# A change to a kernel

A Trainium2 kernel in raw Bass. Each change is traced through the code before it is run; then its result is given, and at the end why.

## The inputs

From the reference program:

~~~python
kernel_name = 'mk_cond_seq_d1_seqx_r4_0988b1'
~~~

The reference program's inputs, by name, type and shape:

~~~text
x: float32 [8, 512, 256]
itok_B_6_14: int32 [8]
L0_cond_ln_g: float32 [256]
L0_cond_ln_b: float32 [256]
L0_cond_subj_emb: float32 [32, 64]
L0_cond_hyp_w1: float32 [64, 128]
L0_cond_hyp_b1: float32 [128]
L0_cond_hyp_w2: float32 [128, 128]
L0_cond_hyp_b2: float32 [128]
L0_cond_sty_w1: float32 [128, 64]
L0_cond_sty_b1: float32 [64]
L0_cond_sty_w2: float32 [64, 512]
L0_cond_sty_b2: float32 [512]
L0_cond_router_w: float32 [256, 8]
L0_cond_exp_w1: float32 [8, 256, 1024]
L0_cond_exp_b1: float32 [8, 1024]
L0_cond_exp_w2: float32 [8, 1024, 256]
L0_cond_exp_b2: float32 [8, 256]
~~~

## The kernel

This version passes the check below. Parts that the changes do not touch are left out, as marked.

~~~python
from contextlib import ExitStack
import concourse.bass as bass
from concourse import mybir
F32 = mybir.dt.float32
F16 = mybir.dt.float16
I32 = mybir.dt.int32
ALU = mybir.AluOpType
ACT = mybir.ActivationFunctionType
AX_X = mybir.AxisListType.X
P = 128
B, T, D = 8, 512, 256
E, FF = 8, 1024
NSUBJ, SE, SH = 32, 64, 128
N = B * T
KD = D // P
FC = FF // P
JB = T // P
NJ = N // P
BP = 4
EP = 32
PARTS = ((0, BP * JB), (BP * JB, NJ))
NBLK = E * NJ
NH = NBLK // P
TILES = (2 * N + E * (P - 1)) // P
ROWS = N + P + 8
WSCALE = 64.0
LN_EPS, T_EPS = 1e-5, 1e-8
UNIT = 2 * FF
UNITS = 2 * E
CHUNK = 512
NSLOT = 8
NHG = 4
NQ = UNIT // CHUNK
FIRST = [(0, 0), (0, 2), (0, 1), (0, 3), (1, 0), (1, 1), (1, 2), (1, 3)]
CHUNKS = 2 * E * (UNIT // CHUNK)
# ... lines 36 to 40 left out
P_RW = P_SW2 + 2 * D
P_SUBJ = P_RW + KD * EP
P_END = P_SUBJ + SE
C_ID, C_SLOT, C_NEGT, C_SLOTCOL, C_Q, C_DJ, C_DESC, C_TOK2, C_T1024 = 0, 128, 256, 328, 400, 401, 405, 413, 415
C_KEY = C_T1024 + 72
C_OF = C_KEY + E
C_FIRST = C_OF + NH * E
C_EPS = C_FIRST + NH * E
C_END = C_EPS + 2
def moe_kernel(nc, x, ids, exp_w1, exp_w2, exp_b2, params, consts, consts16, out):
    h_dram = nc.dram_tensor("h_rows", (ROWS, D), F32).ap()
    g_dram = nc.dram_tensor("gate_rows", (ROWS, E), F32).ap()
    x_v = x.rearrange("b (p j) d -> b p (j d)", j=JB)
    out_v = out[0:N, :].rearrange("(b p j) d -> b p (j d)", b=B, j=JB)
    h_v = h_dram[0:N, :].rearrange("(b p j) d -> b p (j d)", b=B, j=JB)
# ... lines 56 to 58 left out
    with ExitStack() as ctx:
        def sb(name, shape, dt=F32):
            return ctx.enter_context(nc.sbuf_tensor(name, shape, dt))
        def sem(name):
            return ctx.enter_context(nc.semaphore(name))
# ... lines 64 to 68 left out
        BT = JB * D
# ... lines 70 to 79 left out
        cst = sb("cst", [P, C_END])
        c16 = sb("c16", [P, 4 * P], F16)
        par_ = sb("par", [P, P_END])
        zero = sb("zero", [P, D])
        hid32 = sb("hid32", [P, 2, FF])
        hidhi = sb("hidhi", [P, 2, FF], F16)
        hidlo = sb("hidlo", [P, 2, FF], F16)
        b2row = sb("b2row", [P, E * D])
        hg = sb("hg", [P, NHG, D])
        gt = sb("gt", [P, NHG, E])
        ysum = sb("ysum", [P, 2, D])
        yout = sb("yout", [P, 2, D])
        hThi = sb("hThi", [P, 2, D], F16)
        hTlo = sb("hTlo", [P, 2, D], F16)
        step16 = sb("step16", [P, 2, NH, P], F16)
        junk = sb("junk", [P, P])
        idi = sb("idi", [NSUBJ, B], I32)
# ... lines 97 to 120 left out
        stcol = sb("stcol", [P, 2 * NH])
        table = sb("table", [P, NH, P + 2], F16)
        rtile = sb("rtile", [P, 2 + 72 + 8], I32)
        etile = sb("etile", [P, 2 + 72 + 8], I32)
        rkf = sb("rkf", [P, 72])
        tok = sb("tok", [P, 72], I32)
        gates = sb("gates", [P, 72])
        rt = sb("rt", [P, 2, 4])
        rj = sb("rj", [P, 2])
        held_ve = sb("held_ve", [1, 1])
        banks = [ctx.enter_context(nc.psum_tensor(f"bank{i}", [P, 512], F32)) for i in range(8)]
        bk_T = banks[0:6]
        bk_log = (banks[6], banks[4])
        bk_small = banks[4]
        bk_warm = (banks[6], banks[0])
        bk_cnt = banks[1]
        bk_pre = banks[2]
        bk_col = banks[3]
        bk_hid = banks[0:2]
        bk_y = banks[2:4]
        bk_g = banks[4]
        bk_tab = banks[6]
        def bk_back(i):
            return banks[5] if i >= BP and i % 2 == 1 else banks[7]
        ident = cst[:, C_ID:C_ID + P]
        slotrow = cst[:, C_SLOT:C_SLOT + P]
# ... lines 147 to 149 left out
        vcol = par_[:, 0:VEC]
# ... lines 151 to 159 left out
        s_b2, s_init, s_zero, s_spare = sem("b2_loaded"), sem("out_initialised"), sem("zeros_ready"), sem("spare_rows_written")
# ... lines 161 to 178 left out
        s_tbl = sem("slot_differences_ready")
        s_step, s_tab, s_tok = sem("slot_steps_ready"), sem("slot_table_done"), sem("slot_tokens_ready")
        s_gh = [sem(f"rows_gathered{i}") for i in range(NHG)]
        s_gg = [sem(f"gates_gathered{i}") for i in range(NHG)]
        s_gt, s_hi, s_lo = sem("tile_transposed"), sem("tile_hi_ready"), sem("tile_lo_ready")
        s_hm, s_relu, s_split = sem("hidden_products"), sem("hidden_relu"), sem("hidden_split")
        s_ym, s_ys, s_yo = sem("y_products"), sem("y_biased"), sem("y_gated")
        s_gate, s_sc = sem("gates_ready"), sem("y_scattered")
        s_dv = sem("vector_tile_chain")
        def expert_numbers(engine, ap):
            return nc.values_load_multi_w_load_instructions(
                ap, engines=[engine.engine], min_val=0, max_val=E - 1,
                skip_runtime_bounds_check_because="ranks and numbers of the E experts")[1]
        w_bytes = [w[:, :].bitcast(mybir.dt.uint8) for w in (whi, wlo)]
        def weights(w, e, at, n):
            if isinstance(e, int):
                return (whi, wlo)[w][:, e * (2 * UNIT) + at:e * (2 * UNIT) + at + n]
            return w_bytes[w][:, bass.ds(e * (4 * UNIT) + 2 * at, 2 * n)].bitcast(F16)
        def chunk_at(i):
            return FIRST[i] if i < len(FIRST) else (i // NQ, i % NQ)
        def chunks_of(t):
            if t < 3:
                return range(4 + 2 * t, 6 + 2 * t)
            return range(7 + t, min(8 + t, CHUNKS))
        block = ctx.enter_context(nc.Block())
        @block.sync
        def _(sp_):
            def load_x(b):
                sp_.dma_start(xs[b], x_v[b]).then_inc(s_x[b], 16)
            for b in range(2):
                load_x(b)
            sp_.dma_start(par_[:, :], params).then_inc(s_par, 16)
            for b in range(2, B):
                load_x(b)
            sp_.dma_start(c16[:, :], consts16).then_inc(s_cst16, 16)
            for b in range(B):
                sp_.dma_start(out_v[b], x_v[b]).then_inc(s_init, 16)
            sp_.dma_start(b2row[:, :], exp_b2.rearrange("e d -> (e d)").partition_broadcast(P)).then_inc(s_b2, 16)
            def store_h(b):
                sp_.wait_ge(s_hrow, 2 * b + 2)
                sp_.dma_start(h_v[b], hrow[b]).then_inc(s_hst, 16)
            for b in range(B):
                store_h(b)
            sp_.wait_ge(s_ord, 1)
            order = expert_numbers(sp_, nei[0:1, 2, :])
            def load_chunk(i):
                u, q = chunk_at(i)
                e = order[u // 2]
                if u % 2 == 0:
                    src = w1_v[bass.ds(e, 1)][:, :, q // 2:q // 2 + 1, q % 2 * CHUNK:(q % 2 + 1) * CHUNK]
                else:
                    src = w2_v[bass.ds(e, 1)][:, :, 2 * q:2 * q + 2, :]
                src = src.rearrange("a p k f -> (a p) k f")
                sp_.dma_start(stage[:, i % NSLOT, :].rearrange("p (a n) -> p a n", a=src.shape[1]), src).then_inc(s_w[i % NSLOT], 16)
            for i in range(4):
                load_chunk(i)
            sp_.wait_ge(s_gh[0], 16)
            for i in range(4, 8):
                load_chunk(i)
            for i in range(8, CHUNKS):
                sp_.wait_ge(s_wlo, i - 3)
                load_chunk(i)
        @block.gpsimd
        def _(gp):
            gp.memset(zero[:, :], 0.0).then_inc(s_zero, 1)
            def normalise(b):
                gp.wait_ge(s_nrm, b // 2 + 1)
                for j in range(JB):
                    at = b * JB + j
                    ins = gp.tensor_scalar(xs[b][:, j * D:(j + 1) * D], xs[b][:, j * D:(j + 1) * D],
                                           lnv[:, 1, at:at + 1], lnv[:, 2, at:at + 1], ALU.mult, ALU.add)
                ins.then_inc(s_xn, 1)
            for b in range(B):
                normalise(b)
            def combine(part, j0, j1):
                n = j1 - j0
                ex3, exr3, comb3 = (a[:, j0 * E:j1 * E].rearrange("p (j e) -> p j e", e=E) for a in (ex, exr, comb))
                chosen3 = selh[:, :].rearrange("p (e j) -> p j e", e=E)[:, j0:j1, :]
                gp.wait_ge(s_exp, part + 1)
                gp.wait_ge(s_rec, part + 1)
                gp.tensor_tensor(exr3, ex3, m8[:, 5, j0:j1].unsqueeze(2).broadcast_to([P, n, E]), ALU.mult).then_inc(s_gp, 1)
                gp.wait_ge(s_gp, part + 1)
                gp.wait_ge(s_sel, part + 1)
                gp.tensor_tensor(comb3, exr3, chosen3, ALU.mult).then_inc(s_comb, 1)
            for part in range(2):
                combine(part, *PARTS[part])
            def gather(t):
                gp.wait_ge(s_tok, t + 1)
                if t >= NHG:
                    gp.wait_ge(s_gate, t - NHG + 1)
                gp.indirect_dma_start(out=hg[:, t % NHG, :], out_offset=None, in_=h_dram,
                                      in_offset=bass.IndirectOffsetOnAxis(ap=tok[:, t:t + 1], axis=0)).then_inc(s_gh[t % NHG], 16)
            def gather_gates(t):
                gp.wait_ge(s_tok, t + 1)
                if t >= NHG:
                    gp.wait_ge(s_gate, t - NHG + 1)
                gp.indirect_dma_start(out=gt[:, t % NHG, :], out_offset=None, in_=g_dram,
                                      in_offset=bass.IndirectOffsetOnAxis(ap=tok[:, t:t + 1], axis=0)).then_inc(s_gg[t % NHG], 16)
            def scatter(t):
                if t > 0:
                    gp.wait_ge(s_sc, t * 16)
                gp.wait_ge(s_yo, t + 1)
                gp.indirect_dma_start(out=out, out_offset=bass.IndirectOffsetOnAxis(ap=tok[:, t:t + 1], axis=0),
                                      in_=yout[:, t % 2, :], in_offset=None, compute_op=ALU.add).then_inc(s_sc, 16)
            gp.wait_ge(s_zero, 1)
            gp.wait_ge(s_spare, 16 * 6)
            gp.wait_ge(s_hst, 16 * B)
            for t in range(3):
                gather(t)
            gp.wait_ge(s_combst, 16)
            for t in range(2):
                gather_gates(t)
            gp.wait_ge(s_init, 16 * B)
            for t in range(TILES + 2):
                if t >= 2:
                    scatter(t - 2)
                if t + 2 < TILES:
                    gather_gates(t + 2)
                if t + 3 < TILES:
                    gather(t + 3)
            gp.wait_ge(s_sc, 16 * TILES)
        @block.scalar
        def _(act):
            act.dma_start(cst[:, :], consts).then_inc(s_cst, 16)
            act.dma_start(idi[:, :], ids.partition_broadcast(NSUBJ)).then_inc(s_ids, 16)
            act.wait_ge(s_cst, 16)
# ... lines 305 to 312 left out
            S = nc.scalar.activation
            def deviation(i):
                act.wait_ge(s_lnv, i + 1)
                at = slice(2 * i * JB, (2 * i + 2) * JB)
                S(lnv[:, 0, at], mv[:, at, 1], ACT.Sqrt, bias=cst[:, C_EPS:C_EPS + 1]).then_inc(s_sd, 1)
            def time_deviation(i):
                act.wait_ge(s_tst, i + 1)
                for k in range(KD):
                    at = slice(2 * i * KD + k, (2 * i + 2) * KD, KD)
                    ins = S(tnv[:, 7, at], tmv[:, at, 1], ACT.Sqrt, bias=cst[:, C_EPS + 1:C_EPS + 2], scale=g2[:, k:k + 1])
                ins.then_inc(s_tsd, 1)
            act.wait_ge(s_par, 16)
            act.wait_ge(s_cst, 16)
            act.wait_ge(s_sty_pe, 1)
            S(sT[0:SE, 0, :], bk_small[0:SE, 0:B], ACT.Copy).then_inc(s_sty_a, 1)
            deviation(0)
            act.wait_ge(s_sty_pe, 2)
            S(sT[:, 1, :], bk_small[:, B:2 * B], ACT.Relu, bias=vcol[:, V_HB1:V_HB1 + 1]).then_inc(s_sty_a, 1)
            act.wait_ge(s_sty_pe, 3)
            S(sT[:, 2, :], bk_small[:, 2 * B:3 * B], ACT.Identity, bias=vcol[:, V_HB2:V_HB2 + 1]).then_inc(s_sty_a, 1)
            act.wait_ge(s_sty_pe, 4)
            S(sT[0:SH // 2, 3, :], bk_small[0:SH // 2, 3 * B:4 * B], ACT.Relu, bias=vcol[0:SH // 2, V_SB1:V_SB1 + 1]).then_inc(s_sty_a, 1)
            deviation(1)
            act.wait_ge(s_sty_pe, 5)
            for c in range(4):
                dst = (gam, bet)[c // 2][:, :].rearrange("p (b k) -> p k b", k=KD)[:, c % 2, :]
                S(dst, bk_small[:, (4 + c) * B:(5 + c) * B], ACT.Identity, bias=vcol[:, V_SB2 + c:V_SB2 + c + 1]).then_inc(s_sty_a, 1)
            act.wait_ge(s_sty_v, 1)
            S(sp[:, 1, :], sp[:, 0, :], ACT.Exp).then_inc(s_exp1, 1)
# ... lines 342 to 344 left out
            def modulate(b):
                act.wait_ge(s_tr, 2 * b + 2)
                act.wait_ge(s_mc, b // 2 + 1)
                for k in range(KD):
                    at = b * KD + k
                    S(hT[b][:, k * T:(k + 1) * T], bk_T[at % 6][:, :], ACT.Identity, bias=hB[:, at:at + 1], scale=hA[:, at:at + 1]).then_inc(s_h2, 1)
            def half_rows(b, g):
                act.wait_ge(s_back, 2 * b + g + 1)
                S(hrow[b][:, g * 512:(g + 1) * 512], bk_back(2 * b + g)[:, :], ACT.Copy).then_inc(s_hrow, 1)
            def copy_logits(part):
                act.wait_ge(s_lgt, BP * (part + 1))
                S(lgT[part], bk_log[part][:, 0:T], ACT.Copy).then_inc(s_lgs, 1)
            def router_exp(part, j0, j1):
                act.wait_ge(s_m2, part + 1)
                S(m8[:, 4, j0:j1], m8[:, 2, j0:j1], ACT.Exp)
                S(ex[:, j0 * E:j1 * E], d1[:, j0 * E:j1 * E], ACT.Exp).then_inc(s_exp, 1)
# ... lines 361 to 391 left out
            def w_hi(i):
                u, q = chunk_at(i)
                act.wait_ge(s_w[i % NSLOT], 16 * (i // NSLOT + 1))
                S(whi[:, u * UNIT + q * CHUNK:u * UNIT + (q + 1) * CHUNK], stage[:, i % NSLOT, :], ACT.Copy, scale=WSCALE).then_inc(s_whi, 1)
            def relu(t, par, half, e):
                act.wait_ge(s_hm, 2 * t + half + 1)
                for c in range(4 * half, 4 * half + 4):
                    ins = S(hid32[:, par, c * P:(c + 1) * P], bk_hid[half][:, (c - 4 * half) * P:(c - 4 * half + 1) * P],
                            ACT.Relu, bias=vcol[:, bass.ds(e * FC + c, 1)], scale=1.0 / WSCALE)
                ins.then_inc(s_relu, 1)
            def tile_hi(t, par):
                act.wait_ge(s_gt, t + 1)
                S(hThi[:, par, :], bk_g[:, 0:D], ACT.Copy).then_inc(s_hi, 1)
            def gate_y(t, par):
                act.wait_ge(s_ys, t + 1)
                if t >= 2:
                    act.wait_ge(s_sc, t * 16 - 16)
                S(yout[:, par, :], ysum[:, par, :], ACT.Copy, scale=gates[:, t:t + 1]).then_inc(s_yo, 1)
            act.wait_ge(s_ord, 1)
            first = expert_numbers(act, nei[0:1, 2, 0:1])
            for i in range(4):
                w_hi(i)
            tile_hi(0, 0)
            es = [first[0]] * 6
            for t in range(TILES):
                if t >= 8 and t % 4 == 0:
                    if t == 8:
                        act.wait_ge(s_et, 1)
                    es = expert_numbers(act, etile[0:1, t:t + 6])
                relu(t, t % 2, 0, es[2 + t % 4])
                if t + 1 < TILES:
                    tile_hi(t + 1, 1 - t % 2)
                if t >= 2:
                    gate_y(t - 2, t % 2)
                for i in chunks_of(t):
                    w_hi(i)
                relu(t, t % 2, 1, es[2 + t % 4])
            for t in range(TILES, TILES + 2):
                gate_y(t - 2, t % 2)
        @block.tensor
        def _(pe):
            MM = nc.tensor.matmul
            zero16 = zero[:, :].bitcast(F16)
            def warm(n, bank=0):
                for _ in range(n):
                    MM(bk_warm[bank][:, 256:512], zero16[:, 0:P], zero16[:, 0:256], start=True, stop=True)
            def transposes(b, k):
                if k == 0:
                    pe.wait_ge(s_xn, b + 1)
                at = b * KD + k
                if at >= 6:
                    pe.wait_ge(s_h2, at - 5)
                for j in range(JB):
                    ins = nc.tensor.transpose(bk_T[at % 6][:, j * P:(j + 1) * P], xs[b][:, j * D + k * P:j * D + (k + 1) * P], ident)
                ins.then_inc(s_tr, 1)
            def logits(b0, b1):
                pe.wait_ge(s_h2, min(2 * b1, 14))
                if b1 == B:
                    pe.wait_ge(s_h2v, KD)
                for k in range(KD):
                    for b in range(b0, b1):
                        i = b % BP
                        ins = MM(bk_log[b // BP][EP * i:EP * i + EP, 0:T], rw[:, k * EP:(k + 1) * EP], hT[b][:, k * T:(k + 1) * T],
                                 start=(k == 0), stop=(k == KD - 1), tile_position=(0, EP * i))
                        if k == KD - 1:
                            ins.then_inc(s_lgt, 1)
            def logits_of_tokens(part):
                pe.wait_ge(s_lgs, part + 1)
                for j in range(JB):
                    ins = nc.tensor.transpose(bk_log[part][:, j * P:(j + 1) * P], lgT[part][:, j * P:(j + 1) * P], ident)
                ins.then_inc(s_log, 1)
# ... lines 463 to 482 left out
            pe.wait_ge(s_hot, 1)
            MM(bk_small[0:SE, 0:B], subj, onehot[:, 1, :], start=True, stop=True).then_inc(s_sty_pe, 1)
            warm(3)
            pe.wait_ge(s_sty_a, 1)
            MM(bk_small[:, B:2 * B], hw1, sT[0:SE, 0, :], start=True, stop=True).then_inc(s_sty_pe, 1)
            warm(3)
            pe.wait_ge(s_sty_a, 2)
            MM(bk_small[:, 2 * B:3 * B], hw2, sT[:, 1, :], start=True, stop=True).then_inc(s_sty_pe, 1)
            warm(3)
            pe.wait_ge(s_sty_a, 3)
            MM(bk_small[0:SH // 2, 3 * B:4 * B], sw1, sT[:, 2, :], start=True, stop=True).then_inc(s_sty_pe, 1)
            warm(3)
            pe.wait_ge(s_sty_a, 4)
# ... lines 496 to 536 left out
            pe.wait_ge(s_sel, 2)
            MM(bk_cnt[:, 0:NBLK], ones16, selh[:, :], start=True, stop=True).then_inc(s_cnt, 1)
            for h in range(NH):
                ins = MM(bk_col[:, h:h + 1], selh[:, h * P:(h + 1) * P], ones16[:, 0:1], start=True, stop=True)
# ... lines 541 to 553 left out
            def slot_table(t, par):
                if t == 0:
                    pe.wait_ge(s_tbl, 1)
                pe.wait_ge(s_step, t + 1)
                if t > 0:
                    pe.wait_ge(s_tok, t)
                for h in range(NH):
                    ins = MM(bk_tab[:, 0:P + 2], step16[:, par, h, :], table[:, h, :], start=(h == 0), stop=(h == NH - 1))
                ins.then_inc(s_tab, 1)
            def tile_transpose(t):
                pe.wait_ge(s_gh[t % NHG], 16 * (t // NHG + 1))
                for k in range(KD):
                    ins = nc.tensor.transpose(bk_g[:, k * P:(k + 1) * P], hg[:, t % NHG, k * P:(k + 1) * P], ident)
                ins.then_inc(s_gt, 1)
            def products(half, t, e, ty, e_y):
                yhalf = 1 - half
                if t is not None:
                    par = t % 2
                    if half == 0:
                        pe.wait_ge(s_lo, t + 1)
                    if t == 0:
                        pe.wait_ge(s_wlo, 2 + 2 * half)
                    elif t % 8 == 0 and half == 0 and t < 8 * E:
                        pe.wait_ge(s_wlo, NQ * (t // 4 + 1))
                    if t > 0:
                        pe.wait_ge(s_relu, 2 * t + half - 1)
                if ty is not None:
                    par_y = ty % 2
                    pe.wait_ge(s_split, 2 * ty + yhalf + 1)
                    if ty == 0:
                        pe.wait_ge(s_wlo, NQ + 2 + 2 * yhalf)
                    elif ty % 8 == 0 and yhalf == 0 and ty < 8 * E:
                        pe.wait_ge(s_wlo, NQ * (ty // 4 + 2))
                for i in range(4):
                    lhs, rhs = {}, {}
                    if t is not None:
                        c = 4 * half + i
                        lhs = {(w, k): weights(w, e, k * FF + c * P, P) for w in range(2) for k in range(KD)}
                    if ty is not None:
                        c = 4 * yhalf + i
                        rhs = {w: weights(w, e_y, UNIT + c * D, D) for w in range(2)}
                    if not isinstance(e, int):
                        for a in lhs.values():
                            pe.lower_ap(a, for_matmul_weights=True)
                    if not isinstance(e_y, int):
                        for a in rhs.values():
                            pe.lower_ap(a)
                    if t is not None:
                        o = bk_hid[half][:, i * P:(i + 1) * P]
                        n = 0
                        for w, halves in ((0, (hThi, hTlo)), (1, (hThi,))):
                            for k in range(KD):
                                for h in halves:
                                    hid_ins = MM(o, lhs[w, k], h[:, par, k * P:(k + 1) * P], start=(n == 0), stop=(n == 3 * KD - 1))
                                    n += 1
                    if ty is not None:
                        c = 4 * yhalf + i
                        n = 3 * c
                        for h, ws in ((hidhi, (0, 1)), (hidlo, (0,))):
                            for w in ws:
                                y_ins = MM(bk_y[par_y][:, 0:D], h[:, par_y, c * P:(c + 1) * P], rhs[w], start=(n == 0), stop=(n == 3 * FC - 1))
                                n += 1
                if t is not None:
                    hid_ins.then_inc(s_hm, 1)
                if ty is not None:
                    y_ins.then_inc(s_ym, 1)
            warm(5, 1)
            slot_table(0, 0)
            warm(6, 1)
            slot_table(1, 1)
            warm(6, 1)
            slot_table(2, 0)
            warm(6, 1)
            warm(12, 1)
            tile_transpose(0)
            es = [0] * 10
            for t in range(TILES + 1):
                def tile(u):
                    return u if 0 <= u < TILES else None
                if t >= 8 and t % 8 == 0:
                    if t == 8:
                        pe.wait_ge(s_et, 1)
                    es = expert_numbers(pe, rtile[0:1, t:t + 10])
# ... lines 637 to 639 left out
                    tile_transpose(t + 1)
                if 2 <= t < TILES - 3:
                    slot_table(t + 3, (t + 3) % 2)
                products(1, tile(t), e0, tile(t - 1), e1)
                if t < 2:
                    slot_table(t + 3, (t + 3) % 2)
            products(0, None, 0, TILES - 1, es[TILES % 8 + 1])
        @block.vector
        def _(ve):
            links = [0]
            def mark(ins):
                links[0] += 1
                ins.then_inc(s_v, 1)
                return links[0]
            def link(ins):
                ve.wait_ge(s_v, mark(ins))
            V = nc.vector
            g_k, b_k = vcol[:, V_LNG:V_LNG + KD], vcol[:, V_LNB:V_LNB + KD]
            g_bk, b_bk = (a.unsqueeze(1).broadcast_to([P, 2, KD]) for a in (g_k, b_k))
            def stats(b, j0=0, j1=JB):
                if j0 == 0:
                    ve.wait_ge(s_x[b], 16)
                for j in range(j0, j1):
                    ins = V.bn_stats(bns[:, b * JB + j, :], xs[b][:, j * D:(j + 1) * D])
                return mark(ins)
            def moments(i, done):
                ve.wait_ge(s_v, done)
                ve.memset(held_ve[:, :], 0.0)
                for at in range(2 * i * JB, (2 * i + 2) * JB):
                    ins = V.bn_aggr(mv[:, at, :], bns[:, at, :])
                ins.then_inc(s_lnv, 1)
            def inverse(i):
                at = slice(2 * i * JB, (2 * i + 2) * JB)
                ve.wait_ge(s_sd, i + 1)
                return mark(V.reciprocal(lnv[:, 1, at], lnv[:, 0, at]))
            def shift(i, done):
                at = slice(2 * i * JB, (2 * i + 2) * JB)
                ve.wait_ge(s_v, done)
                V.scalar_tensor_tensor(out=lnv[:, 2, at], in0=mv[:, at, 0], scalar=-1.0, in1=lnv[:, 1, at],
                                       op0=ALU.mult, op1=ALU.mult).then_inc(s_nrm, 1)
            def time_stats(b, k):
                ve.wait_ge(s_tr, b * KD + k + 1)
                return mark(V.bn_stats(tns[:, b * KD + k, :], bk_T[(b * KD + k) % 6][:, :]))
            def time_moments(i, done):
                ve.wait_ge(s_v, done)
                ve.memset(held_ve[:, :], 0.0)
                for at in range(2 * i * KD, (2 * i + 2) * KD):
                    ins = V.bn_aggr(tmv[:, at, :], tns[:, at, :])
                ins.then_inc(s_tst, 1)
            def cols(r, i):
                return tnv[:, r, 2 * i * KD:(2 * i + 2) * KD]
            def pairs(a):
                return a.rearrange("p (b k) -> p b k", k=KD)
            def mean_gained(i):
                ve.wait_ge(s_tst, i + 1)
                return mark(V.tensor_tensor(pairs(cols(1, i)), pairs(tmv[:, 2 * i * KD:(2 * i + 2) * KD, 0]), g_bk, ALU.mult))
            def mean_of_h(i, done):
                ve.wait_ge(s_v, done)
                return mark(V.tensor_tensor(pairs(cols(3, i)), pairs(cols(1, i)), b_bk, ALU.add))
            def less_mean(i, done):
                ve.wait_ge(s_v, done)
                return mark(V.tensor_tensor(pairs(cols(5, i)), b_bk, pairs(cols(3, i)), ALU.subtract))
            def less_mean_gam(i, done):
                ve.wait_ge(s_v, done)
                return mark(V.tensor_tensor(cols(6, i), cols(5, i), gam[:, 2 * i * KD:(2 * i + 2) * KD], ALU.mult))
            def time_inverse(i):
                ve.wait_ge(s_tsd, i + 1)
                return mark(V.reciprocal(cols(4, i), cols(7, i)))
            def scales(i, done):
                ve.wait_ge(s_v, done)
                V.tensor_tensor(hA[:, 2 * i * KD:(2 * i + 2) * KD], cols(4, i), gg[:, 2 * i * KD:(2 * i + 2) * KD], ALU.mult)
                return mark(V.tensor_tensor(cols(0, i), cols(4, i), cols(6, i), ALU.mult))
            def shifts(i, done):
                at = slice(2 * i * KD, (2 * i + 2) * KD)
                ve.wait_ge(s_v, done)
                V.tensor_tensor(hB[:, at], cols(0, i), bet[:, at], ALU.add).then_inc(s_mc, 1)
            def modulate(b):
                ve.wait_ge(s_tr, 2 * b + 2)
                ve.wait_ge(s_mc, b // 2 + 1)
                for k in range(KD):
                    at = b * KD + k
                    V.tensor_scalar(hT[b][:, k * T:(k + 1) * T], bk_T[at % 6][:, :], hA[:, at:at + 1], hB[:, at:at + 1],
                                    ALU.mult, ALU.add).then_inc(s_h2v, 1)
            def by_token(a, part):
                j0, j1 = PARTS[part]
                return a[:, j0 * E:j1 * E].rearrange("p (j e) -> p j e", e=E)
            def by_expert(a, part):
                j0, j1 = PARTS[part]
                return a[:, j0 * E:j1 * E].rearrange("p (j e) -> p e j", e=E)
            def of_tokens(i, part):
                j0, j1 = PARTS[part]
                return m8[:, i, j0:j1]
            def over(i, part):
                return of_tokens(i, part).unsqueeze(2).broadcast_to([P, BP * JB, E])
            desc_b = desc.unsqueeze(1).broadcast_to([P, BP * JB, E])
            def part_logits(part):
                return bk_log[part][:, 0:T].rearrange("p (j b e) -> p b j e", b=BP, e=EP)[:, :, :, 0:E]
            def largest(part):
                ve.wait_ge(s_log, part + 1)
                return mark(V.tensor_reduce(of_tokens(0, part).rearrange("p (b j) -> p b j", b=BP), part_logits(part), AX_X, ALU.max))
            def less_largest(part, done):
                ve.wait_ge(s_v, done)
                m04 = of_tokens(0, part).rearrange("p (b j) -> p b j", b=BP)
                j0, j1 = PARTS[part]
                V.tensor_tensor(d1[:, j0 * E:j1 * E].rearrange("p (b j e) -> p b j e", b=BP, e=E), part_logits(part),
                                m04.unsqueeze(3).broadcast_to([P, BP, JB, E]), ALU.subtract).then_inc(s_d, 1)
            def at_largest(part):
                ve.wait_ge(s_d, part + 1)
                return mark(V.scalar_tensor_tensor(out=by_token(tm, part), in0=by_token(d1, part), scalar=0.0, in1=desc_b,
                                                   op0=ALU.is_ge, op1=ALU.mult))
            def first_at(i, a, part, done):
                ve.wait_ge(s_v, done)
                return mark(V.tensor_reduce(of_tokens(i, part), by_token(a, part), AX_X, ALU.max))
            def first_chosen(part, done):
                ve.wait_ge(s_v, done)
                return mark(V.tensor_tensor(by_token(oh1, part), desc_b, over(1, part), ALU.is_equal))
            def others(part, done):
                ve.wait_ge(s_v, done)
                return mark(V.scalar_tensor_tensor(out=by_token(d2, part), in0=by_token(oh1, part), scalar=-3e38,
                                                   in1=by_token(d1, part), op0=ALU.mult, op1=ALU.add))
            def second_largest(part, done):
                ve.wait_ge(s_v, done)
                V.tensor_reduce(of_tokens(2, part), by_token(d2, part), AX_X, ALU.max).then_inc(s_m2, 1)
            def at_second(part):
                ve.wait_ge(s_m2, part + 1)
                return mark(V.tensor_tensor(by_token(tm, part), by_token(d2, part), over(2, part), ALU.is_ge))
            def second_numbers(part, done):
                ve.wait_ge(s_v, done)
                return mark(V.tensor_tensor(by_token(d2, part), by_token(tm, part), desc_b, ALU.mult))
            def second_chosen(part, done):
                ve.wait_ge(s_v, done)
                return mark(V.tensor_tensor(by_token(tm, part), desc_b, over(3, part), ALU.is_equal))
            def both_chosen(part, done):
                j0, j1 = PARTS[part]
                ve.wait_ge(s_v, done)
                V.tensor_tensor(selh[:, :].rearrange("p (e j) -> p e j", e=E)[:, :, j0:j1], by_expert(tm, part), by_expert(oh1, part),
                                ALU.add).then_inc(s_sel, 1)
            def two_sum(part):
                ve.wait_ge(s_exp, part + 1)
                return mark(V.tensor_scalar(of_tokens(4, part), of_tokens(4, part), 1.0, None, ALU.add))
            def reciprocal(part, done):
                ve.wait_ge(s_v, done)
                V.reciprocal(of_tokens(5, part), of_tokens(4, part)).then_inc(s_rec, 1)
# ... lines 783 to 787 left out
            ve.wait_ge(s_v, n)
            V.tensor_scalar(onehot[:, 1, :], onehot[:, 0, :], cst[0:NSUBJ, C_Q:C_Q + 1], None, ALU.is_equal).then_inc(s_hot, 1)
            moments(0, stats(1, 1, 4))
            V.tensor_copy(table[:, :, P:P + 2], cst[:, C_DJ:C_DJ + 2 * NH].rearrange("p (h c) -> p h c", h=NH))
# ... lines 792 to 889 left out
            def by_row(a):
                return a.unsqueeze(2).broadcast_to([P, E, E])
            def by_column(a):
                return a.unsqueeze(1).broadcast_to([P, E, E])
# ... lines 894 to 933 left out
            ve.wait_ge(s_v, n)
            V.tensor_tensor(dsel3[:, :, 0], sel3[:, :, 0], gap, ALU.subtract).then_inc(s_ds, 1)
            ve.wait_ge(s_col, 1)
            ve.wait_ge(s_v, n_of)
# ... lines 938 to 941 left out
            def slot_steps(t, par):
                for h in range(NH):
                    ins = V.tensor_scalar(step16[:, par, h, :], slotrow, stcol[:, h:h + 1], cst[:, C_NEGT + t:C_NEGT + t + 1],
                                          ALU.subtract, ALU.is_ge)
                ins.then_inc(s_step, 1)
# ... lines 947 to 959 left out
            def tokens_compare(t):
                ve.wait_ge(s_tab, t + 1)
                V.tensor_scalar(junk[:, :], bk_tab[:, 0:P], cst[:, C_SLOTCOL + t:C_SLOTCOL + t + 1], None, ALU.is_le).then_inc(s_dv, 1)
                V.tensor_tensor_reduce(rj[:, :], bk_tab[:, P:P + 2], cst[:, C_TOK2:C_TOK2 + 2], 1.0, float((B - 1) * T + JB - 1),
                                       ALU.mult, ALU.add, rt[:, t % 2, 1:2]).then_inc(s_dv, 1)
            def tokens_count(par, done):
                ve.wait_ge(s_dv, done)
                V.tensor_reduce(rt[:, par, 0:1], junk[:, :], AX_X, ALU.add).then_inc(s_dv, 1)
            def tokens_place(par, done):
                ve.wait_ge(s_dv, done)
                V.tensor_scalar(rt[:, par, 2:3], rt[:, par, 0:1], float(P), qcol, ALU.is_ge, ALU.mult)
                V.scalar_tensor_tensor(out=rt[:, par, 3:4], in0=rt[:, par, 0:1], scalar=float(JB), in1=rt[:, par, 1:2],
                                       op0=ALU.mult, op1=ALU.add).then_inc(s_dv, 1)
            def tokens_index(t, par, done):
                ve.wait_ge(s_dv, done)
                V.tensor_tensor(tok[:, t:t + 1], rt[:, par, 2:3], rt[:, par, 3:4], ALU.add).then_inc(s_tok, 1)
            def gate(t, e):
                ve.wait_ge(s_gg[t % NHG], 16 * (t // NHG + 1))
                V.tensor_copy(gates[:, t:t + 1], gt[:, t % NHG, bass.ds(e, 1)]).then_inc(s_gate, 1)
            def w_lo(i):
                u, q = chunk_at(i)
                at = slice(u * UNIT + q * CHUNK, u * UNIT + (q + 1) * CHUNK)
                ve.wait_ge(s_whi, i + 1)
                V.scalar_tensor_tensor(out=wlo[:, at], in0=stage[:, i % NSLOT, :], scalar=WSCALE, in1=whi[:, at],
                                       op0=ALU.mult, op1=ALU.subtract).then_inc(s_wlo, 1)
            def tile_lo(t, par):
                ve.wait_ge(s_hi, t + 1)
                V.tensor_tensor(hTlo[:, par, :], bk_g[:, 0:D], hThi[:, par, :], ALU.subtract).then_inc(s_lo, 1)
            def split_hi(t, par, half):
                ve.wait_ge(s_relu, 2 * t + half + 1)
                a, b = half * 512, half * 512 + 512
                V.tensor_copy(hidhi[:, par, a:b], hid32[:, par, a:b]).then_inc(s_dv, 1)
            def split_lo(par, half, done):
                a, b = half * 512, half * 512 + 512
                ve.wait_ge(s_dv, done)
                V.tensor_tensor(hidlo[:, par, a:b], hid32[:, par, a:b], hidhi[:, par, a:b], ALU.subtract).then_inc(s_split, 1)
            def bias_y(t, par, e):
                ve.wait_ge(s_ym, 2 * t + 2)
                V.scalar_tensor_tensor(out=ysum[:, par, :], in0=bk_y[par][:, 0:D], scalar=1.0 / WSCALE,
                                       in1=b2row[:, bass.ds(e * D, D)], op0=ALU.mult, op1=ALU.add).then_inc(s_ys, 1)
            ge3 = ge.rearrange("p (t e) -> p t e", e=E)
            def rank_starts():
                link(V.tensor_scalar(nei[:, 6, :], keys, float(E * (P - 1)), None, ALU.add))
                link(V.tensor_single_scalar(nei[:, 7, :], nei[:, 6, :], -E * P, ALU.bitwise_and))
                link(V.tensor_copy(ne[:, 4, :], nei[:, 7, :]))
                link(V.tensor_tensor_scan(ne[:, 8, :], zero[:, 0:E], ne[:, 4, :], 0.0, ALU.add, ALU.add))
                V.tensor_copy(ne[:, 10, :], nei[:, 2, :])
                link(V.tensor_tensor(ne[:, 9, :], ne[:, 8, :], ne[:, 4, :], ALU.subtract))
                V.tensor_copy(ne[:, 11, 0:1], ne[:, 10, 0:1])
                link(V.tensor_tensor(ne[:, 11, 1:E], ne[:, 10, 1:E], ne[:, 10, 0:E - 1], ALU.subtract))
            def ranks_begun():
                t1024 = cst[:, C_T1024:C_T1024 + 72].unsqueeze(2).broadcast_to([P, 72, E])
                V.tensor_tensor(ge3, t1024, ne[:, 9, :].unsqueeze(1).broadcast_to([P, 72, E]), ALU.is_ge).then_inc(s_rk, 1)
            def rank_of_tiles():
                ve.wait_ge(s_rk, 1)
                V.tensor_reduce(rkf[:, :], ge3, AX_X, ALU.add).then_inc(s_rk, 1)
            def expert_steps():
                ve.wait_ge(s_rk, 2)
                V.tensor_scalar(rtile[:, 2:74], rkf[:, :], -1.0, None, ALU.add)
                V.tensor_tensor(ge3, ge3, ne[:, 11, :].unsqueeze(1).broadcast_to([P, 72, E]), ALU.mult).then_inc(s_rk, 1)
            def expert_of_tiles():
                ve.wait_ge(s_rk, 3)
                V.tensor_reduce(rkf[:, :], ge3, AX_X, ALU.add).then_inc(s_rk, 1)
            def tile_experts():
                ve.wait_ge(s_rk, 4)
                V.tensor_copy(etile[:, 2:74], rkf[:, :]).then_inc(s_et, 1)
            def lookup(t, at):
                tokens_compare(t)
                tokens_count(t % 2, at + 2)
                tokens_place(t % 2, at + 3)
                tokens_index(t, t % 2, at + 4)
                return at + 4
# ... lines 1032 to 1037 left out
            slot_steps(4, 0)
            w_lo(0)
            w_lo(1)
            tile_lo(0, 0)
            for i in range(2, 4):
                w_lo(i)
            ve.wait_ge(s_b2, 16)
            es = [first[0]] * 6
            for t in range(TILES):
                if t >= 8 and t % 4 == 0:
                    if t == 8:
                        ve.wait_ge(s_et, 1)
                    es = expert_numbers(ve, etile[0:1, t:t + 6])
                par, other = t % 2, 1 - t % 2
                tokens = 2 <= t < TILES - 3
                if t >= 2:
                    bias_y(t - 2, par, es[t % 4])
                split_hi(t, par, 0)
                if tokens:
                    tokens_compare(t + 3)
                if t + 1 < TILES:
                    tile_lo(t + 1, other)
                if t < 2:
# ... lines 1061 to 1089 left out
                    rank_of_tiles()
                if t == 5:
                    expert_steps()
                if t == 6:
                    expert_of_tiles()
                    tile_experts()
            bias_y(TILES - 2, 1, es[2 + (TILES - 2) % 4])
            bias_y(TILES - 1, 0, es[2 + (TILES - 1) % 4])
def constants():
    import numpy as np
    c = np.zeros((P, C_END), np.float32)
    q = np.arange(P)
    c[:, C_ID:C_ID + P] = np.eye(P)
    c[:, C_SLOT:C_SLOT + P] = q
    t = np.arange(72)
    c[:, C_NEGT:C_NEGT + 72] = -P * t
    c[:, C_SLOTCOL:C_SLOTCOL + 72] = P * t + q[:, None]
    c[:, C_Q] = q
    pair = np.arange(NBLK)
    for i, v in enumerate((pair % NJ // JB, pair % JB)):
        step = np.diff(v, prepend=v[-1])
        for h in range(NH):
            c[:, C_DJ + 2 * h + i] = step[h * P:(h + 1) * P]
    c[:, C_DESC:C_DESC + E] = E - np.arange(E)
    c[:, C_TOK2] = T
    c[:, C_TOK2 + 1] = 1
    c[:, C_T1024:C_T1024 + 72] = E * P * t
    c[:, C_KEY:C_KEY + E] = E - 1 - np.arange(E)
    for h in range(NH):
        of = (h * P + q) // NJ
        c[q, C_OF + h * E + of] = 1 / E
        first = q % NJ == 0
        c[q[first], C_FIRST + h * E + of[first]] = 1
    c[:, C_EPS], c[:, C_EPS + 1] = LN_EPS, T_EPS
    c16 = np.zeros((P, 4 * P), np.float16)
    c16[:, 0:P] = q[:, None] <= q
    c16[:, P:2 * P] = 1
    same = q[:, None] // NJ == q // NJ
    c16[:, 2 * P:3 * P] = same & (q[:, None] < q)
    c16[:, 3 * P:4 * P] = same & (q[:, None] == q - 1)
    return c, c16
# ... lines 1131 to 1133 left out
    def put(at, m):
        p[:m.shape[0], at:at + m.shape[1]] = m
    def down(v):
        return v.reshape(-1, min(P, v.size)).T
    put(0, down(a["exp_b1"]))
    for at, n in ((V_LNG, "ln_g"), (V_LNB, "ln_b"), (V_HB1, "hyp_b1"), (V_HB2, "hyp_b2"), (V_SB1, "sty_b1"), (V_SB2, "sty_b2"),
                  ):
        put(at, down(a[n]))
    for at, n in ((P_HW1, "hyp_w1"), (P_HW2, "hyp_w2"), (P_SW1, "sty_w1"), (P_SW2, "sty_w2"), (P_SUBJ, "subj_emb")):
# ... lines 1143 to 1146 left out
def kernel(**inputs):
# ... lines 1148 to 1155 left out
    for name in ("x", "itok_B_6_14", "exp_w1", "exp_w2", "exp_b2", "params", "consts", "consts16"):
        arrays[f"in_{name}"] = a[name]
        args.append(nc.dram_tensor(f"in_{name}", a[name].shape, mybir.dt.from_np(a[name].dtype), kind="ExternalInput").ap())
    args.append(nc.dram_tensor("out_rows", (ROWS, D), F32, kind="ExternalOutput").ap())
# ... lines 1160 to 1163 left out
~~~

## The check

Each version is built for the chip and then run in the instruction-level simulator with its race detector on. The run must end, and the outputs must be finite and agree with the reference within bounds. A version can fail by a data race, a semaphore race, a deadlock, NaN or inf, wrong values, a read of memory that it has not written, or a refusal by the build. The simulator fills memory that was never written with NaN and refuses most reads of bytes that still belong to an earlier tile.

## Change 1, to the kernel above

~~~diff
--- before.py
+++ after.py
@@ -46,7 +46,8 @@
 C_OF = C_KEY + E
 C_FIRST = C_OF + NH * E
 C_EPS = C_FIRST + NH * E
-C_END = C_EPS + 2
+C_ONE = C_EPS + 2
+C_END = C_ONE + 2
 def moe_kernel(nc, x, ids, exp_w1, exp_w2, exp_b2, params, consts, consts16, out):
     h_dram = nc.dram_tensor("h_rows", (ROWS, D), F32).ap()
     g_dram = nc.dram_tensor("gate_rows", (ROWS, E), F32).ap()
@@ -87,7 +88,7 @@
         b2row = sb("b2row", [P, E * D])
         hg = sb("hg", [P, NHG, D])
         gt = sb("gt", [P, NHG, E])
-        ysum = sb("ysum", [P, 2, D])
+        gb2 = sb("gb2", [P, 2, D])
         yout = sb("yout", [P, 2, D])
         hThi = sb("hThi", [P, 2, D], F16)
         hTlo = sb("hTlo", [P, 2, D], F16)
@@ -124,7 +125,7 @@
         etile = sb("etile", [P, 2 + 72 + 8], I32)
         rkf = sb("rkf", [P, 72])
         tok = sb("tok", [P, 72], I32)
-        gates = sb("gates", [P, 72])
+        gates = sb("gates", [P, 72, 2])
         rt = sb("rt", [P, 2, 4])
         rj = sb("rj", [P, 2])
         held_ve = sb("held_ve", [1, 1])
@@ -182,7 +183,7 @@
         s_gg = [sem(f"gates_gathered{i}") for i in range(NHG)]
         s_gt, s_hi, s_lo = sem("tile_transposed"), sem("tile_hi_ready"), sem("tile_lo_ready")
         s_hm, s_relu, s_split = sem("hidden_products"), sem("hidden_relu"), sem("hidden_split")
-        s_ym, s_ys, s_yo = sem("y_products"), sem("y_biased"), sem("y_gated")
+        s_ym, s_ys, s_yo = sem("y_products"), sem("gated_bias"), sem("y_gated")
         s_gate, s_sc = sem("gates_ready"), sem("y_scattered")
         s_dv = sem("vector_tile_chain")
         def expert_numbers(engine, ap):
@@ -399,19 +400,27 @@
                     ins = S(hid32[:, par, c * P:(c + 1) * P], bk_hid[half][:, (c - 4 * half) * P:(c - 4 * half + 1) * P],
                             ACT.Relu, bias=vcol[:, bass.ds(e * FC + c, 1)], scale=1.0 / WSCALE)
                 ins.then_inc(s_relu, 1)
+            def relu_last(t, par, e):
+                for pair in range(2):
+                    act.wait_ge(s_hm, 2 * t + 2 + pair)
+                    for c in range(4 + 2 * pair, 6 + 2 * pair):
+                        ins = S(hid32[:, par, c * P:(c + 1) * P], bk_hid[1][:, (c - 4) * P:(c - 3) * P],
+                                ACT.Relu, bias=vcol[:, bass.ds(e * FC + c, 1)], scale=1.0 / WSCALE)
+                    ins.then_inc(s_relu, 1)
             def tile_hi(t, par):
                 act.wait_ge(s_gt, t + 1)
                 S(hThi[:, par, :], bk_g[:, 0:D], ACT.Copy).then_inc(s_hi, 1)
-            def gate_y(t, par):
-                act.wait_ge(s_ys, t + 1)
+            def gated_bias(t, par, e):
+                act.wait_ge(s_gate, t + 1)
                 if t >= 2:
-                    act.wait_ge(s_sc, t * 16 - 16)
-                S(yout[:, par, :], ysum[:, par, :], ACT.Copy, scale=gates[:, t:t + 1]).then_inc(s_yo, 1)
+                    act.wait_ge(s_yo, t - 1)
+                S(gb2[:, par, :], b2row[:, bass.ds(e * D, D)], ACT.Copy, scale=gates[:, t, 0:1]).then_inc(s_ys, 1)
             act.wait_ge(s_ord, 1)
             first = expert_numbers(act, nei[0:1, 2, 0:1])
             for i in range(4):
                 w_hi(i)
             tile_hi(0, 0)
+            act.wait_ge(s_b2, 16)
             es = [first[0]] * 6
             for t in range(TILES):
                 if t >= 8 and t % 4 == 0:
@@ -421,13 +430,15 @@
                 relu(t, t % 2, 0, es[2 + t % 4])
                 if t + 1 < TILES:
                     tile_hi(t + 1, 1 - t % 2)
-                if t >= 2:
-                    gate_y(t - 2, t % 2)
+                if t >= 1:
+                    gated_bias(t - 1, 1 - t % 2, es[1 + t % 4])
                 for i in chunks_of(t):
                     w_hi(i)
-                relu(t, t % 2, 1, es[2 + t % 4])
-            for t in range(TILES, TILES + 2):
-                gate_y(t - 2, t % 2)
+                if t < TILES - 1:
+                    relu(t, t % 2, 1, es[2 + t % 4])
+            e = es[2 + (TILES - 1) % 4]
+            gated_bias(TILES - 1, (TILES - 1) % 2, e)
+            relu_last(TILES - 1, (TILES - 1) % 2, e)
         @block.tensor
         def _(pe):
             MM = nc.tensor.matmul
@@ -565,8 +576,9 @@
                 for k in range(KD):
                     ins = nc.tensor.transpose(bk_g[:, k * P:(k + 1) * P], hg[:, t % NHG, k * P:(k + 1) * P], ident)
                 ins.then_inc(s_gt, 1)
-            def products(half, t, e, ty, e_y):
-                yhalf = 1 - half
+            def products(half, t, e, ty, e_y, yhalf=None, last=False):
+                if yhalf is None:
+                    yhalf = 1 - half
                 if t is not None:
                     par = t % 2
                     if half == 0:
@@ -586,6 +598,11 @@
                         pe.wait_ge(s_wlo, NQ * (ty // 4 + 2))
                 for i in range(4):
                     lhs, rhs = {}, {}
+                    if last and i == 2:
+                        if t is not None:
+                            hid_ins.then_inc(s_hm, 1)
+                        else:
+                            pe.wait_ge(s_split, 2 * ty + 3)
                     if t is not None:
                         c = 4 * half + i
                         lhs = {(w, k): weights(w, e, k * FF + c * P, P) for w in range(2) for k in range(KD)}
@@ -627,7 +644,7 @@
             warm(12, 1)
             tile_transpose(0)
             es = [0] * 10
-            for t in range(TILES + 1):
+            for t in range(TILES - 1):
                 def tile(u):
                     return u if 0 <= u < TILES else None
                 if t >= 8 and t % 8 == 0:
@@ -643,7 +660,14 @@
                 products(1, tile(t), e0, tile(t - 1), e1)
                 if t < 2:
                     slot_table(t + 3, (t + 3) % 2)
-            products(0, None, 0, TILES - 1, es[TILES % 8 + 1])
+            t = TILES - 1
+            e2, e1, e0 = es[t % 8], es[t % 8 + 1], es[t % 8 + 2]
+            products(0, None, e0, t - 2, e2, yhalf=1)
+            products(0, t, e0, t - 1, e1, yhalf=0)
+            products(0, None, e0, t - 1, e1, yhalf=1)
+            products(1, t, e0, None, e0, last=True)
+            products(0, None, e0, t, e0, yhalf=0)
+            products(0, None, e0, t, e0, yhalf=1, last=True)
         @block.vector
         def _(ve):
             links = [0]
@@ -975,7 +999,8 @@
                 V.tensor_tensor(tok[:, t:t + 1], rt[:, par, 2:3], rt[:, par, 3:4], ALU.add).then_inc(s_tok, 1)
             def gate(t, e):
                 ve.wait_ge(s_gg[t % NHG], 16 * (t // NHG + 1))
-                V.tensor_copy(gates[:, t:t + 1], gt[:, t % NHG, bass.ds(e, 1)]).then_inc(s_gate, 1)
+                V.tensor_tensor(gates[:, t, :], gt[:, t % NHG, bass.ds(e, 1)].broadcast_to([P, 2]),
+                                cst[:, C_ONE:C_ONE + 2], ALU.mult).then_inc(s_gate, 1)
             def w_lo(i):
                 u, q = chunk_at(i)
                 at = slice(u * UNIT + q * CHUNK, u * UNIT + (q + 1) * CHUNK)
@@ -993,10 +1018,19 @@
                 a, b = half * 512, half * 512 + 512
                 ve.wait_ge(s_dv, done)
                 V.tensor_tensor(hidlo[:, par, a:b], hid32[:, par, a:b], hidhi[:, par, a:b], ALU.subtract).then_inc(s_split, 1)
-            def bias_y(t, par, e):
+            def split_last(t, par, pair, done):
+                a, b = 512 + pair * 256, 768 + pair * 256
+                ve.wait_ge(s_relu, 2 * t + 2 + pair)
+                V.tensor_copy(hidhi[:, par, a:b], hid32[:, par, a:b]).then_inc(s_dv, 1)
+                ve.wait_ge(s_dv, done)
+                V.tensor_tensor(hidlo[:, par, a:b], hid32[:, par, a:b], hidhi[:, par, a:b], ALU.subtract).then_inc(s_split, 1)
+            def gate_y(t, par):
                 ve.wait_ge(s_ym, 2 * t + 2)
-                V.scalar_tensor_tensor(out=ysum[:, par, :], in0=bk_y[par][:, 0:D], scalar=1.0 / WSCALE,
-                                       in1=b2row[:, bass.ds(e * D, D)], op0=ALU.mult, op1=ALU.add).then_inc(s_ys, 1)
+                ve.wait_ge(s_ys, t + 1)
+                if t >= 2:
+                    ve.wait_ge(s_sc, t * 16 - 16)
+                V.scalar_tensor_tensor(out=yout[:, par, :], in0=bk_y[par][:, 0:D], scalar=gates[:, t, 1:2],
+                                       in1=gb2[:, par, :], op0=ALU.mult, op1=ALU.add).then_inc(s_yo, 1)
             ge3 = ge.rearrange("p (t e) -> p t e", e=E)
             def rank_starts():
                 link(V.tensor_scalar(nei[:, 6, :], keys, float(E * (P - 1)), None, ALU.add))
@@ -1041,9 +1075,8 @@
             tile_lo(0, 0)
             for i in range(2, 4):
                 w_lo(i)
-            ve.wait_ge(s_b2, 16)
             es = [first[0]] * 6
-            for t in range(TILES):
+            for t in range(TILES - 1):
                 if t >= 8 and t % 4 == 0:
                     if t == 8:
                         ve.wait_ge(s_et, 1)
@@ -1051,7 +1084,7 @@
                 par, other = t % 2, 1 - t % 2
                 tokens = 2 <= t < TILES - 3
                 if t >= 2:
-                    bias_y(t - 2, par, es[t % 4])
+                    gate_y(t - 2, par)
                 split_hi(t, par, 0)
                 if tokens:
                     tokens_compare(t + 3)
@@ -1093,8 +1126,15 @@
                 if t == 6:
                     expert_of_tiles()
                     tile_experts()
-            bias_y(TILES - 2, 1, es[2 + (TILES - 2) % 4])
-            bias_y(TILES - 1, 0, es[2 + (TILES - 1) % 4])
+            t, par = TILES - 1, (TILES - 1) % 2
+            gate_y(t - 2, par)
+            split_hi(t, par, 0)
+            split_lo(par, 0, at + 1)
+            gate(t, es[2 + t % 4])
+            gate_y(t - 1, 1 - par)
+            split_last(t, par, 0, at + 2)
+            split_last(t, par, 1, at + 3)
+            gate_y(t, par)
 def constants():
     import numpy as np
     c = np.zeros((P, C_END), np.float32)
@@ -1121,6 +1161,7 @@
         first = q % NJ == 0
         c[q[first], C_FIRST + h * E + of[first]] = 1
     c[:, C_EPS], c[:, C_EPS + 1] = LN_EPS, T_EPS
+    c[:, C_ONE], c[:, C_ONE + 1] = 1.0, 1.0 / WSCALE
     c16 = np.zeros((P, 4 * P), np.float16)
     c16[:, 0:P] = q[:, None] <= q
     c16[:, P:2 * P] = 1
~~~

### Trace

1. The diff in order:
- Constants: C_ONE adds two cst columns.
- Buffers: `ysum` becomes `gb2` [P,2,D], and `gates` becomes [P,72,2].
- Scalar engine: `relu_last` waits on s_hm in two steps and reads bk_hid[1] (banks[1]) in pairs. `gated_bias` writes gb2 and increments s_ys. `act.wait_ge(s_b2, 16)` moves here, and the loop tail changes.
- Tensor engine: `products` gets `yhalf` and `last`, with a mid-loop s_hm increment or s_split wait. The loop ends at TILES-1, followed by six explicit calls.
- Vector engine: `gate` writes two columns. `split_last` is new. `gate_y` reads bk_y, gates and gb2, writes yout and increments s_yo. The tail is explicit.
- `constants()` fills the new columns.

2. Sizes. TILES = (8192 + 1016) // 128 = 71, so the last tile is t = 70 with par 0. The growth is 8 B for cst and 288 B for gates per partition, and gb2 is as large as ysum was. C_END widens the tile and the numpy array together. The two columns receive 1.0 and 1/64, so they are written before use.

3. Arithmetic. Before, the result was gate * (y/64 + b2). Now gb2 = gate * b2 and yout = y * (gate/64) + gb2, with `gates[:, t, 1:2]` = gate/64. These are equal up to rounding. `gate` reads a [P,1] column broadcast to two and a [P,2] constant, both in SBUF. `gate_y` has one PSUM tensor input, bk_y, and one SBUF tensor input, which is legal.

4. Who protects b2row now? Its only reader is `gated_bias` on the scalar engine, after `act.wait_ge(s_b2, 16)`. The removed vector wait has no reader left behind it.

5. gb2 hand-off. At tile 0 `gated_bias` waits s_gate >= 1 and raises s_ys to 1, and `gate_y(0)` waits s_ys >= 1. At tile 2 it overwrites slot 0 after s_yo >= 1, which is the completion of `gate_y(0)`. At tile 70 it waits s_yo >= 69, which is `gate_y(68)`. Reads and writes of gb2 are closed in both directions.

6. Could those waits form a cycle? In scalar trip t, `gated_bias(t-1)` needs s_gate >= t and s_yo >= t-2. The latter is `gate_y(t-3)`, issued in vector trip t-1. The loop's `gate` call is partly left out, but the printed tail places `gate(t)` inside trip t. At the tail, `gated_bias(70)` needs `gate(70)`, which follows `gate_y(68)`, `split_hi(70,0)` and `split_lo`. Those need relu(70, half 0), already issued. `gate_y(69)` needs s_ys >= 70 from `gated_bias(69)`, issued before `gated_bias(70)`. No cycle appears.

7. yout reuse. `gate_y(t)` waits s_sc >= 16(t-1), which is the full completion of scatter(t-2). Each scatter waits for the previous one, so no mixed increments satisfy it.

8. Tensor tail, expert numbers. At t = 64, es comes from rtile[64:74], so tile u sits at index u-62. For t = 70, es[6], es[7] and es[8] are tiles 68, 69 and 70. On the scalar side, the load at t = 68 puts tile 70 at index 4 = 2 + 70 % 4 and tile 69 at 3. Both match.

9. Tensor tail, y products. The loop ends with tile 68's yhalf 0. The tail runs 68 half 1 (s_split >= 138), 69 half 0 (139), 69 half 1 (140), 70 half 0 (141) and 70 half 1 (142, then `2 * ty + 3` = 143 at i == 2). `split_last` raises 142 and 143 after columns 512:768 and 768:1024, which are chunks 4,5 and 6,7. s_ym reaches 138, 140 and 142, as `gate_y` expects. The starting value of `at` is left out, so only the relative s_dv steps can be checked: +1, +2, +3 match three increments.

10. y banks. Tile 70 writes banks[2] only after s_split >= 141, and that split follows `gate_y(68)`, the reader of banks[2]. While `gate_y(69)` reads banks[3], the tensor engine writes banks[1] or banks[2]. These are different banks.

11. Tensor tail, hidden products. `products(0, 70, ...)` raises s_hm to 141. `products(1, 70, e0, None, e0, last=True)` first waits s_relu >= 140, so relu(69, half 1) has finished reading banks[1]. Chunks i = 0 and 1 write banks[1][:, 0:256]. At i == 2, `hid_ins.then_inc(s_hm, 1)` attaches to the last matmul of i = 1, giving 142. After i = 3 it becomes 143. `relu_last` waits 142 and 143, so the counts match.

12. What does the tensor engine do after 142? The i == 2 branch with t given holds only the increment and no wait. The wait in the other arm, `pe.wait_ge(s_split, ...)`, applies only when t is None. The twelve matmuls of i = 2 and 3 therefore continue at once into `bk_hid[1][:, 256:512]`.

13. What does the scalar engine do after 142? `S(hid32[...], bk_hid[1][:, (c - 4) * P:(c - 3) * P], ...)` for c = 4 and 5 reads `bk_hid[1][:, 0:256]`. Could something hold it until 143? Only the second pair waits 143. `gated_bias(70)` precedes it, but its conditions come from the vector engine and do not wait for the tensor engine to finish bank 1.

14. Do the disjoint columns save it? The bytes differ, but both ranges lie in the 2 KiB banks[1], on all 128 partitions and so in all four quadrants. The Trainium skill's PSUM page states that a TensorE write and a ScalarE read of one bank and quadrant at once raise PSUM_COLLISION even on disjoint columns, and that such accesses must be guarded by bank. In the old form, one s_hm increment came after all four chunks, and the next matmuls went to other banks, so the bank had one user at a time. `bk_warm = (banks[6], banks[0])` likewise keeps warming matmuls off banks[6] once slot tables use it.

15. Ranking. Numbers, counts and buffer reuse close as far as the printed lines go. The open place is the last tile's half 1, where increment 142 releases a scalar read of banks[1] while matmuls write that bank with no ordering. The forecast is a PSUM bank conflict between the tensor engine and the scalar engine, reported as a data race.

Verdict before the run: it fails with a data race (chance of passing: 12 in 100).

### Result

The version failed with a data race.

~~~text
PsumBankConflict: PSUM bank conflict (core 0): Activation READ(bank1) and the earlier PE WRITE(bank1) both use PSUM bank 1, partitions 0-31, and nothing orders them: the earlier instruction is PE instruction #5668 and engine Activation is only synchronized with PE instructions through #5656.
Prior Instruction I-19240 :  PE Matmult out=[dt.float32@bank1_set+384:[[512, 128], [1, 128]]] in=[dt.float16@hThi_set+128:[[512, 128], [1, 128]], dt.float16@wlo_set:R[PE_tmp_19233][[32768, 128], [1, 128]]] start_tensor_calc=False stop_tensor_calc=True tile_size=(128, 128) tile_position=(0, 0)  update:S[hidden_products]++1
Current Instruction I-6507 : ACT Activation out=[dt.float32@hid32_set+512:[[2048, 128], [1, 128]]] in=[dt.float32@bank1_set:[[512, 128], [1, 128]], dt.float32@par_set:R[Activation_tmp_6505][[1035, 128], [1, 1]], 0.015625, 0] func=ActivationFunctionType.Relu 
~~~

## Trying a fix

Steps 12 to 14 found it: PE #5668 is the last matmul of i = 3 (bank1+384), and Activation, synchronized through #5656, is `relu_last` pair 0. The second pair needs another bank: `bk_hid[0]`, once `relu(70, half 0)` has read it (`s_relu` 141).

~~~diff
--- before.py
+++ after.py
@@ -405,5 +405,5 @@
                     act.wait_ge(s_hm, 2 * t + 2 + pair)
                     for c in range(4 + 2 * pair, 6 + 2 * pair):
-                        ins = S(hid32[:, par, c * P:(c + 1) * P], bk_hid[1][:, (c - 4) * P:(c - 3) * P],
+                        ins = S(hid32[:, par, c * P:(c + 1) * P], bk_hid[1 - pair][:, (c - 4) * P:(c - 3) * P],
                                 ACT.Relu, bias=vcol[:, bass.ds(e * FC + c, 1)], scale=1.0 / WSCALE)
                     ins.then_inc(s_relu, 1)
@@ -602,4 +602,5 @@
                         if t is not None:
                             hid_ins.then_inc(s_hm, 1)
+                            pe.wait_ge(s_relu, 2 * t + 1)
                         else:
                             pe.wait_ge(s_split, 2 * ty + 3)
@@ -617,5 +618,5 @@
                             pe.lower_ap(a)
                     if t is not None:
-                        o = bk_hid[half][:, i * P:(i + 1) * P]
+                        o = bk_hid[0 if last and i >= 2 else half][:, i * P:(i + 1) * P]
                         n = 0
                         for w, halves in ((0, (hThi, hTlo)), (1, (hThi,))):
~~~

Pair 0 is read from banks[1] while the tensor engine writes pair 1 to banks[0], whose last reader is counted by `s_relu` 141. That relu needs only `s_hm` 141, raised earlier, so the new wait cannot close a cycle. No buffer grows and no count changes. The remaining risk is a second fault behind the first, most likely in the `at` offsets of the vector tail, whose start is left out. A pass is likely. Chance of passing: 87 in 100.

The patched version passed the check.

The run confirms that the second bank removes the conflict; the patched version was not run on a chip. It cures the fault and keeps the split into pairs. The added `s_relu` 141 wait is needed to reuse banks[0]. It gives up the freedom of pair 1's products to run before `relu(70, half 0)` ends. "needs only `s_hm` 141" holds for that relu's own wait; earlier scalar work precedes it, including `gated_bias(68)`, which needs `s_yo` 67.

## Why change 1 failed

The deciding rule is in the message and on the Trainium skill's PSUM page: two engines must be ordered per bank and quadrant, even on disjoint columns. Before the change, the single increment after all four chunks protected the bank. On a chip the overlap would raise PSUM_COLLISION and mostly return wrong data to the reader. The failing version was not run there.

The trace in hindsight. Steps 12 to 14 decided it and hold. The message bears out step 13, which found that `gated_bias(70)` does not hold the read back. Step 6 (where `gate(t)` sits in the loop) and step 9 (the starting value of `at`) rested partly on left-out lines. The patched version leaves those lines alone and passes, which supports them in the simulator.

To carry over. When one semaphore increment over a PSUM bank is split so that a reader can start earlier, check which bank the producer writes next. Disjoint columns of the same bank and quadrant still need ordering between any two of TensorE, ScalarE and VectorE.
